# A change to a kernel

A Trainium2 kernel in raw Bass. Each change is traced through the code before it is run; then its result is given, and at the end why.

## The kernel

This version passes the check below. Parts that the changes do not touch are left out, as marked.

~~~python
from contextlib import ExitStack
import numpy as np
import concourse.bass as bass
from concourse import mybir
F32 = mybir.dt.float32
I32 = mybir.dt.int32
F32R = mybir.dt.float32r
BF16 = mybir.dt.bfloat16
ALU = mybir.AluOpType
ACT = mybir.ActivationFunctionType
AX_X = mybir.AxisListType.X
P = 128
HD = 8
NG = 4
SQ = 32
BT = P // SQ
BIG = float(2.0 ** 100)
EPS = 1e-5
def shape_constants(B, S):
    c = np.arange(P)
    one = np.float32
# ... lines 22 to 26 left out
    ang = (np.arange(S, dtype=one)[None, :] * inv[f][:, None]).astype(one)
    sign = np.where(c % HD < 4, -1.0, 1.0).astype(one)[:, None]
    out["rope"] = np.concatenate([np.cos(ang), np.sin(ang) * sign], axis=1).astype(one)
    e, t = c % 8, c // 8
    same = e[:, None] == e[None, :]
    out["same_expert"] = same.astype(one)
# ... lines 33 to 39 stand in the diff
def perceiver_block(nc, x, ctx_in, mask, Wq, bq, Wk, bk, Wv, bv, Wo, bo,
                    w_q, w_k, w_v, w_o, Wg, W1, W2,
                    c_ident, c_head, c_rope, c_same, c_earlier, c_rank, c_head16, c_query, out):
    NB, S, D = x.shape
    S2 = ctx_in.shape[1]
    T = NB * S
    NT = T // P
    KC = (S2 - 1) // P
    E, F = Wg.shape[1], W1.shape[2]
    FC = F // P
    CAP = max(1, T // E)
# ... lines 51 to 68 stand in the diff
        same = sb("same", [P, P])
        earlier = sb("earlier", [P, P])
        rank = sb("rank", [P, 8])
        wq_s = sb("wq_s", [P, P])
        wk_s = sb("wk_s", [P, P])
# ... lines 74 to 81 stand in the diff
        qbias = sb("qbias", [P, 1])
        ones1 = sb("ones1", [1, P])
        sw_q = sb("sw_q", [P, P])
        sw_k = sb("sw_k", [P, NG * HD])
        sw_v = sb("sw_v", [P, NG * HD])
# ... lines 87 to 94 stand in the diff
        stats = sb("stats", [P, NT, 6])
        mv = sb("mv", [P, NT, 2])
# ... lines 97 to 103 stand in the diff
        xn = sb("xn", [P, 2, 4, P])
        xg = sb("xg", [P, 2, 512])
        xt = sb("xt", [P, 4, P])
        KB = sb("KB", [P, 4, BT, NG, SQ])
        VB = sb("VB", [P, 4, BT, NG, HD])
        zero_row = sb("zero_row", [P, P])
        warm = sb("warm", [1, 1])
        thr = sb("thr", [P, 1], I32)
        cross = ExitStack()
# ... lines 113 to 134 stand in the diff
        XH = sb("XH", [P, T], F32R)
        XL = sb("XL", [P, T], F32R)
        QKR = sb("QKR", [P, 4, 2, P])
        QD = sb("QD", [P, 4, BT, 4, SQ])
        SP = sb("SP", [P, 4, BT, P])
        TQ = sb("TQ", [P, 4, 4, P])
        SX = sb("SX", [P, 4, 16, SQ])
        smx = sb("smx", [P, 4, 16])
# ... lines 143 to 152 stand in the diff
        assert NB == P
# ... lines 154 to 179 left out
        dve_c = sem("dve_c")
# ... lines 181 to 188 left out
        x_biased = sem("x_biased")
# ... lines 190 to 202 stand in the diff
        ev_t = sem("ev_t")
        ev_o = sem("ev_o")
        pe_o = sem("pe_o")
        pool_c = sem("pool_c")
        pool_o = sem("pool_o")
        pool_q = sem("pool_q")
        pool_m = sem("pool_m")
        dve_min = sem("dve_min")
        act_exp = sem("act_exp")
        sel_ok = sem("sel_ok")
        ld_last = sem("ld_last")
        ld_ml = sem("ld_ml")
        pe_clt = sem("pe_clt")
        dve_clt = sem("dve_clt")
        pe_vl = sem("pe_vl")
        pe_kl = sem("pe_kl")
        vl_ok = sem("vl_ok")
        klt_ok = sem("klt_ok")
        klb_ok = sem("klb_ok")
        mlb_ok = sem("mlb_ok")
# ... lines 223 to 229 stand in the diff
        m_coef = sem("m_coef")
# ... lines 231 to 295 left out
        block = ctx.enter_context(nc.Block())
        x_tiles = x.rearrange("(i b) s d -> (b s) i d", b=BT)
        out_tiles = out.rearrange("(i b) s d -> (b s) i d", b=BT)
        bits = list(range(29, -1, -1))
# ... lines 300 to 315 stand in the diff
                    if not isinstance(t, int) or 0 <= t - lag < n:
                        body(t - lag, (j - lag) % width)
            fill = width * ((lags + width - 1) // width + 1)
            for t in range(fill):
                step(t, t % width)
# ... lines 321 to 326 left out
        def mm(o, l, r, start=True, stop=True):
            return nc.tensor.matmul(o, l, r, start=start, stop=stop, skip_group_check=True)
        def tr(o, i, n=P):
            return nc.tensor.transpose(o, i, ident[0:n, 0:n])
# ... lines 331 to 336 left out
        N_S = 16 * (len(small_s) + 1 + NG)
        @block.sync
        def _(sp):
            for j in range(NLX):
                n = NT // NLX
# ... lines 342 to 360 stand in the diff
            for g in range(NG):
                sp.dma_start(sw_o[g * 32:(g + 1) * 32, :],
                             w_o.rearrange("(k g d) c -> g k d c", k=NG, g=4)[g]).then_inc(ld_s, 16)
            sp.dma_start(ML[:, :], mask.rearrange("(i b) s k -> (b s) i k", b=BT)[:, :, KEYS],
                         allow_slow_non_contiguous=True).then_inc(ld_ml, 16)
            sp.wait_ge(st_vl, 16)
            for b in range(BT):
# ... lines 368 to 376 stand in the diff
                sp.dma_start(out_tiles[:, bass.ds(g * 4, 4), :], X[:, bass.ds(g * 4, 4), :]).then_inc(st_out, 16)
            for g in range(LATE):
                sp.wait_ge(f_late, (g + 1) * (4 * E))
                store(g)
            with sp.Fori(LATE, NT // 4) as g:
                sp.wait_ge(f_x, (g - (LATE - 1)) * (4 * E))
                store(g)
            sp.wait_ge(st_out, 16 * (NT // 4))
        @block.scalar
        def _(act):
            act.dma_start(CLAST, ctx_in[:, KC * P, :]).then_inc(ld_last, 16)
            for dst, src in small_q:
                act.dma_start(dst[:, :], src).then_inc(ld_q, 16)
            for j, bvec in enumerate((bq, bk, bv)):
                act.dma_start(bias[:, j:j + 1], bvec.rearrange("(c a) -> c a", a=1)).then_inc(ld_q, 16)
            act.dma_start(brow[:, :], bo.rearrange("(a c) -> a c", a=1)).then_inc(ld_q, 16)
            act.wait_ge(warm_ok, 1)
            GX = NT // NLX // 4
            def root(u, h):
                if u % GX == 0:
                    act.wait_ge(n0_std, u // GX + 1)
                    part = std[:, u * 4:(u + GX) * 4]
                    nc.scalar.activation(part, part, ACT.Sqrt).then_inc(n0_rstd, 1)
            def evac_x(u, h):
                act.wait_ge(n0_tr, u + 1)
                wait_reuse(act, n0_q, u - 1)
                nc.scalar.activation(xg[:, h, :], psum[h][:, :], ACT.Copy).then_inc(n0_xt, 1)
            def evac_q(u, h):
                act.wait_ge(n0_q, u + 1)
                nc.scalar.activation(QT[:, bass.ds(u * 512, 512)], psum[2 + h][:, :], ACT.Identity,
                                     bias=qbias[:, :], scale=-SCALE).then_inc(n0_qt, 1)
            for u in range(NT // 4 + 1):
# ... lines 409 to 411 left out
                if u == 1:
# ... lines 413 to 468 stand in the diff
                wait_reuse(act, pe_ra, u - 1)
                nc.scalar.activation(SPREAD[:, j, :, :].rearrange("p i (h d) -> p (i h) d", d=HD),
                                     COEF[:, 0, 4 * u:4 * u + 4, :].rearrange("p i (h a) -> p (i h) a", a=1)
                                     .broadcast_to([P, 64, HD]), ACT.Copy).then_inc(act_spread, 1)
            def evac_inverse(u, j):
                act.wait_ge(pe_ra, u + 1)
                wait_reuse(act, pool_t1, u - 1)
                nc.scalar.activation(RTO[:, j, :], psum[6 + j][:, :], ACT.Copy).then_inc(act_r, 1)
# ... lines 477 to 482 left out
            nc.scalar.activation(W1H[:, :, :], w1_s[:, :, :], ACT.Copy).then_inc(w1_h, 1)
# ... lines 484 to 486 left out
            def centre(t, j):
                wait_reuse(act, a_tr, t - 3)
                nc.scalar.activation(xn[:, 0, j, :], X[:, bass.ds(t, 1), :].rearrange("p a c -> p (a c)"), ACT.Identity,
                                     bias=shift[:, bass.ds(t, 1)], scale=rstd[:, bass.ds(t, 1)]).then_inc(a_xn, 1)
# ... lines 491 to 506 left out
            def own_values(t, j):
                act.wait_ge(a_v, t + 1)
                wait_reuse(act, a_o, t - 3)
                for g in range(NG):
                    rows = slice(g * 32, g * 32 + 32)
# ... lines 512 to 515 left out
            def own_keys(t, j):
                act.wait_ge(a_qk, t + 1)
                wait_reuse(act, a_s, t - 3)
                for g in range(NG):
                    rows = slice(g * 32, g * 32 + 32)
# ... lines 521 to 548 left out
            def keep(i, e):
                act.wait_ge(f_y, i * E + e + 1)
                nc.scalar.activation(KEPT[i][e], psum[4 + e % 2][:, :], ACT.Copy).then_inc(f_keep, 1)
# ... lines 552 to 560 left out
        def _(pool):
# ... lines 562 to 565 left out
            nc.gpsimd.memset(VB[:, :, :, :, :], 0.0).then_inc(zero_ok, 1)
# ... lines 567 to 584 stand in the diff
                    ALU.mult).then_inc(pool_c, 1)
                pool.wait_ge(pool_c, 2 * t + 1)
                nc.gpsimd.tensor_tensor(own[:, :, 0:2], own[:, :, 0:2], own[:, :, 2:4], ALU.add).then_inc(pool_c, 1)
# ... lines 588 to 628 stand in the diff
                wait_reuse(pool, pe_rb, u - 1)
                nc.gpsimd.tensor_tensor(SPREAD[:, 2 + j, :, :].rearrange("p i (h d) -> p (i h) d", d=HD),
                                        VLT[:, 4 * u:4 * u + 4, :].rearrange("p i (h d) -> p (i h) d", d=HD),
                                        COEF[:, 1, 4 * u:4 * u + 4, :].rearrange("p i (h a) -> p (i h) a", a=1)
                                        .broadcast_to([P, 64, HD]), ALU.mult).then_inc(pool_clv, 1)
            def weigh_out(u, j):
                pool.wait_ge(act_r, u + 1)
                wait_reuse(pool, dve_otn, u - 1)
                nc.gpsimd.tensor_tensor(OTP[:, j, :, :].rearrange("p n k -> p (n k)"), OT[:, u * 512:(u + 1) * 512],
                                        RTO[:, j, :], ALU.mult).then_inc(pool_t1, 1)
            pool.wait_ge(pool_o, NT)
            pool.wait_ge(ld_vl, 16 * BT)
# ... lines 641 to 674 left out
        def _(pe):
            pe.wait_ge(ld_q, N_Q)
            pe.wait_ge(ld_last, 16)
            tr(psum[6][:, 0:P], CLAST).then_inc(pe_clt, 1)
            mm(psum[4][0:1, 0:P], bias[:, 2:3], wo_s[:, :]).then_inc(brow_pe, 1)
            pe.wait_ge(ones_ok, 1)
            pe.wait_ge(brow_ok, 1)
            mm(psum[5][:, 0:P], ones1[0:1, :], brow[0:1, :]).then_inc(brow_all, 1)
            def turn_norm(u, h):
                wait_reuse(pe, n0_xt, u - 1)
                for j in range(4):
                    pe.wait_ge(n0_xn, 4 * u + (j + 1))
                    last = tr(psum[h][:, j * P:(j + 1) * P], xn[:, h, j, :])
                last.then_inc(n0_tr, 1)
            def queries(u, h):
                pe.wait_ge(n0_xt, u + 1)
# ... lines 691 to 819 stand in the diff
                last.then_inc(pe_ra, 1)
# ... lines 821 to 827 stand in the diff
                last.then_inc(pe_rb, 1)
            def out_project(u, j):
                pe.wait_ge(dve_otn, u + 1)
                wait_reuse(pe, dve_x1, u - 1)
                for i in range(4):
                    last = mm(psum[2 + j][:, i * P:(i + 1) * P],
# ... lines 834 to 976 left out
        def _(dve):
            V = nc.vector
            chain = [0]
            def link(ins):
                chain[0] += 1
                ins.then_inc(dve_c, 1)
                dve.wait_ge(dve_c, chain[0])
# ... lines 984 to 1012 left out
            for q in range(NLX):
# ... lines 1014 to 1026 left out
                if q == 0:
                    dve.wait_ge(ld_q, N_Q)
                    V.tensor_scalar(qbias[:, :], bias[:, 0:1], -SCALE, None, ALU.mult).then_inc(n0_bias, 1)
                    dve.wait_ge(brow_pe, 1)
                    V.tensor_tensor(brow[:, :], brow[:, :], psum[4][0:1, 0:P], ALU.add).then_inc(brow_ok, 1)
# ... lines 1032 to 1036 left out
            for a in range(2):
                for w, s in ((0, a), (1, 1 - a)):
                    V.tensor_copy(wqk[:, w, :].rearrange("p (h a f) -> p h a f", h=NG * 4, a=2)[:, :, a, :],
                                  qv[:, :, s, :])
                    last = V.tensor_copy(
# ... lines 1042 to 1113 stand in the diff
                dve.wait_ge(pool_t1, u + 1)
                dve.wait_ge(pe_rb, u + 1)
                wait_reuse(dve, pe_x1, u - 1)
                V.tensor_tensor(OTP[:, 2 + j, :, :].rearrange("p n k -> p (n k)"),
                                OTP[:, j, :, :].rearrange("p n k -> p (n k)"), psum[j], ALU.add).then_inc(dve_otn, 1)
            def cross_residual(u, j):
                dve.wait_ge(pe_x1, u + 1)
                xi = X[:, 4 * u:4 * u + 4, :].rearrange("p i c -> p (i c)")
                V.tensor_tensor(xi, xi, psum[2 + j], ALU.add).then_inc(dve_x1, 1)
# ... lines 1123 to 1200 left out
            for k, bit in enumerate(bits):
                V.tensor_scalar(cmpf, prt, thr[:, :].bitcast(F32), 0.0, ALU.is_ge, ALU.add,
                                accum_out=cnt[:, :]).then_inc(t_dve, 1)
# ... lines 1204 to 1212 left out
            V.tensor_scalar(GT[:, :, :].rearrange("p a t -> p (a t)"), prt, thf, 0.0, ALU.is_gt, ALU.add,
                            accum_out=cnt[:, :]).then_inc(t_dve, 1)
            dve.wait_ge(t_pe, 2 + nb)
            link(V.tensor_scalar(need[:, 0:1], psum[7][:, 0:1], -1.0, float(CAP), ALU.mult, ALU.add))
            for a in range(HALVES):
                link(V.tensor_scalar(EQ[:, a, :], PRT[:, a, :], thf, 0.0, ALU.is_equal, ALU.add,
                                     accum_out=tot[:, a:a + 1]))
# ... lines 1220 to 1247 left out
            def add(i, e, outputs, done):
# ... lines 1249 to 1272 left out
def kernel(**inputs):
# ... lines 1274 to 1281 left out
    B, S, D = inputs["x"].shape
# ... lines 1283 to 1291 left out
~~~

## The check

Each version is built for the chip and then run in the instruction-level simulator with its race detector on. The run must end, and the outputs must be finite and agree with the reference within bounds. A version can fail by a data race, a semaphore race, a deadlock, NaN or inf, wrong values, a read of memory that it has not written, or a refusal by the build. The simulator fills memory that was never written with NaN and refuses most reads of bytes that still belong to an earlier tile.

## Change 1, to the kernel above

~~~diff
--- before.py
+++ after.py
@@ -33,7 +33,7 @@
     out["earlier_tile"] = (same & (t[:, None] < t[None, :])).astype(one)
     head = c // HD
     out["head16"] = (head[:, None] == np.arange(16)[None, :]).astype(one)
-    out["same_query"] = (c[:, None] % SQ == c[None, :] % SQ).astype(one)
+    out["same_query"] = (c[:, None] % SQ == np.arange(SQ)[None, :]).astype(one)
     out["rank"] = np.broadcast_to(8.0 - np.arange(8), (P, 8)).astype(one).copy()
     return out
 _CONSTS = ["ident", "headmask", "rope", "same_expert", "earlier_tile", "rank", "head16", "same_query"]
@@ -51,18 +51,17 @@
     assert (D, S, NB % BT, S2 - KC * P, E) == (P, SQ, 0, 1, 8)
     SCALE = 1.0 / float(np.sqrt(np.float32(HD)))
     HALVES = NT // 16
-    NP = NB // 2
     KEYS = KC * P
+    KBL = KEYS // 32
+    NH = 16
     with ExitStack() as ctx:
         def sb(name, shape, dt=F32):
             return ctx.enter_context(nc.sbuf_tensor(name, shape, dt))
         def sem(name):
             return ctx.enter_context(nc.semaphore(name))
-        banks01 = [ctx.enter_context(nc.psum_tensor(f"bank{i}", [P, 512], F32)) for i in range(2)]
         EB = ctx.enter_context(nc.psum_tensor("energy", [P, NG, 512], F32))
-        banks67 = [ctx.enter_context(nc.psum_tensor(f"bank{i}", [P, 512], F32)) for i in (6, 7)]
-        psum = [banks01[0][:, :], banks01[1][:, :]] + [EB[:, k, :] for k in range(NG)] \
-            + [banks67[0][:, :], banks67[1][:, :]]
+        AUX = ctx.enter_context(nc.psum_tensor("aux", [P, 4, 512], F32))
+        psum = [AUX[:, 0, :], AUX[:, 1, :]] + [EB[:, k, :] for k in range(NG)] + [AUX[:, 2, :], AUX[:, 3, :]]
         ident = sb("ident", [P, P])
         headmask = sb("headmask", [P, 4])
         rope = sb("rope", [P, 2, S])
@@ -74,8 +73,8 @@
         wv_s = sb("wv_s", [P, P])
         wo_s = sb("wo_s", [P, P])
         head16 = sb("head16", [P, 16])
-        query = sb("query", [P, P])
-        SEL_Q = sb("SEL_Q", [P, P], BF16)
+        query = sb("query", [P, SQ])
+        SEL_Q = sb("SEL_Q", [P, SQ], BF16)
         bias = sb("bias", [P, 3])
         brow = sb("brow", [1, P])
         BROW = sb("BROW", [P, P])
@@ -87,8 +86,6 @@
         sw_o = sb("sw_o", [P, P])
         wqk = sb("wqk", [P, 4, P])
         wg_s = sb("wg_s", [P, E])
-        w1_s = sb("w1_s", [P, E, F])
-        w2_s = sb("w2_s", [P, E, FC, P])
         X = sb("X", [P, NT, P])
         QT = sb("QT", [P, T])
         OT = sb("OT", [P, T])
@@ -97,7 +94,8 @@
         std = sb("std", [P, NT])
         rstd = sb("rstd", [P, NT])
         shift = sb("shift", [P, NT])
-        STAT = sb("STAT", [P, NT, BT, 2, NG])
+        STAT = sb("STAT", [P, NT, 2, NH])
+        ELAST = sb("ELAST", [P, NT, NH])
         ML = sb("ML", [P, NT], I32)
         MLB = sb("MLB", [P, NT])
         VL = sb("VL", [P, P])
@@ -113,22 +111,22 @@
         def sbc(name, shape, dt=F32):
             return cross.enter_context(nc.sbuf_tensor(name, shape, dt))
         KLT = sbc("KLT", [P, NB])
-        KLB = sbc("KLB", [P, NB, 16])
-        DIFF = sbc("DIFF", [P, 2, 4, NT, NG])
-        MIN = sbc("MIN", [P, 4, NT, NG])
-        TOTAL = sbc("TOTAL", [P, 4, NT, NG])
-        COEF = sbc("COEF", [P, 2, NT, 4 * NG])
+        KLB = sbc("KLB", [P, NB, NH])
+        DIFF = sbc("DIFF", [P, 2, NT, NH])
+        MIN = sbc("MIN", [P, NT, NH])
+        TOTAL = sbc("TOTAL", [P, NT, NH])
+        COEF = sbc("COEF", [P, 2, NT, NH])
         VLT = sbc("VLT", [P, NT, P])
         OC = sbc("OC", [P, 2, BT * P])
-        CX = sbc("CX", [P, 4, 2, KC, P])
-        MK = sbc("MK", [P, 4, 2, KEYS], I32)
-        MZ = sbc("MZ", [P, 4, 2, KEYS], BF16)
-        CT = sbc("CT", [P, 2, 2 * KEYS])
-        KS = sbc("KS", [P, 2, 2 * KEYS])
-        VT = sbc("VT", [P, 4, 2 * KEYS])
+        CX = sbc("CX", [P, 2, BT, KC, P])
+        MK = sbc("MK", [P, 2, BT, KEYS], I32)
+        MZ = sbc("MZ", [P, 2, BT, KEYS], BF16)
+        CT = sbc("CT", [P, 2, BT, KEYS])
+        KS = sbc("KS", [P, 2, BT, KEYS])
+        VT = sbc("VT", [P, 2, KBL, P])
         QB = sbc("QB", [P, 2, BT, 4, SQ])
-        PR = sbc("PR", [P, BT, NG, KEYS])
-        PT = sbc("PT", [P, 2, NG, KEYS])
+        PR = sbc("PR", [P, 2, NG, 2, KEYS])
+        PT = sbc("PT", [P, NH, KBL, SQ])
         cross.close()
         W1H = sb("W1H", [P, E, F], F32R)
         W1L = sb("W1L", [P, E, F], F32R)
@@ -143,10 +141,11 @@
         ssum = sb("ssum", [P, 4, 16])
         sinv = sb("sinv", [P, 4, 16])
         SO = sb("SO", [P, 4, P])
+        w1_s = sb("w1_s", [P, E, F])
+        w2_s = sb("w2_s", [P, E, FC, P])
         SPREAD = TQ
         RTO = xg
         OTP = SX
-        ELAST = DIFF[:, 1, :, :, :]
         CLAST = xt[:, 0, :]
         CLT = xt[:, 1, :]
         v_last = nc.dram_tensor("v_last", (NB, P), F32, kind="Internal").ap()
@@ -190,13 +189,13 @@
         brow_all = sem("brow_all")
         brow_sp = sem("brow_sp")
         n0_bias = sem("n0_bias")
-        ld_ctx = [sem(f"ld_ctx{k}") for k in range(4)]
-        ld_mask = [sem(f"ld_mask{k}") for k in range(4)]
+        ld_ctx = [sem(f"ld_ctx{k}") for k in range(2)]
+        ld_mask = [sem(f"ld_mask{k}") for k in range(2)]
         pe_l = sem("pe_l")
         pe_k = sem("pe_k")
         pe_v = sem("pe_v")
         pe_s = sem("pe_s")
-        pe_t = sem("pe_t")
+        pe_go = sem("pe_go")
         ev_l = sem("ev_l")
         ev_k = sem("ev_k")
         ev_w = sem("ev_w")
@@ -223,7 +222,7 @@
         st_vl = sem("st_vl")
         ld_vl = sem("ld_vl")
         pe_el = sem("pe_el")
-        pe_stat = sem("pe_stat")
+        el_ok = sem("el_ok")
         m_diff = sem("m_diff")
         m_exp = sem("m_exp")
         m_inv = sem("m_inv")
@@ -300,16 +299,16 @@
         def wait_reuse(eng, s, v):
             if not (isinstance(v, int) and v <= 0):
                 eng.wait_ge(s, v)
-        def pair(i, r):
-            return 4 * i + r, r % 4, 2 * i + r // 2
-        def step_range(eng, step):
-            for p in range(8):
-                step(p // 4, p % 4)
-            with eng.Fori(2, NP // 4 - 1) as i:
-                for r in range(4):
-                    step(i, r)
-            for p in range(NP - 4, NP):
-                step(p // 4, p % 4)
+        def tile_range(eng, tile):
+            for t in range(4):
+                tile(t, t % 2)
+            with eng.Fori(2, NT // 2 - 1) as i:
+                for h in range(2):
+                    tile(2 * i + h, h)
+            for t in range(NT - 2, NT):
+                tile(t, t % 2)
+        def static(t):
+            return isinstance(t, int)
         def pipeline(eng, stages, n, width, lags):
             def step(t, j):
                 for lag, body in stages:
@@ -342,19 +341,19 @@
                 sp.dma_start(X[:, j * n:(j + 1) * n, :], x_tiles[:, j * n:(j + 1) * n, :]).then_inc(ld_x[j], 16)
             for dst, src in small_x:
                 sp.dma_start(dst[:, :], src).then_inc(ld_wx, 16)
-            def load_pair(p, k, first):
+            def load_tile(t, i, h, first):
                 if not first:
-                    sp.wait_ge(pe_l, p - 3)
-                for e in range(2):
-                    sp.dma_start(CX[:, k, e, :, :], ctx_in[bass.ds(2 * p + e, 1), 0:KEYS, :]
-                                 .rearrange("a (j p) c -> p (a j) c", p=P)).then_inc(ld_ctx[k], 16)
+                    sp.wait_ge(pe_l, t - 1)
+                for b in range(BT):
+                    sp.dma_start(CX[:, h, b, :, :], ctx_in[bass.ds(BT * t + b, 1), 0:KEYS, :]
+                                 .rearrange("a (j p) c -> p (a j) c", p=P)).then_inc(ld_ctx[h], 16)
                 if not first:
-                    sp.wait_ge(pool_m, p - 3)
-                for e in range(2):
-                    sp.dma_start(MK[:, k, e, :], mask[bass.ds(2 * p + e, 1), :, 0:KEYS]
-                                 .broadcast_to([4, SQ, KEYS])).then_inc(ld_mask[k], 16)
-            for p in range(4):
-                load_pair(p, p, True)
+                    sp.wait_ge(pool_m, t - 1)
+                for b in range(BT):
+                    sp.dma_start(MK[:, h, b, :], mask[bass.ds(BT * t + b, 1), :, 0:KEYS]
+                                 .broadcast_to([4, SQ, KEYS])).then_inc(ld_mask[h], 16)
+            for t in range(2):
+                load_tile(t, 0, t, True)
             for dst, src in small_s:
                 sp.dma_start(dst[:, :], src).then_inc(ld_s, 16)
             sp.dma_start(rope[:, :, :], c_rope.rearrange("p (a s) -> p a s", a=2)).then_inc(ld_s, 16)
@@ -368,9 +367,10 @@
                 sp.dma_start(VLT[b * SQ:(b + 1) * SQ, :, :],
                              v_last.rearrange("(i b a) c -> b a i c", b=BT, a=1)[b].broadcast_to([SQ, NT, P]))\
                     .then_inc(ld_vl, 16)
-            with sp.Fori(1, NP // 4) as i:
-                for k in range(4):
-                    load_pair(i * 4 + k, k, False)
+            with sp.Fori(1, NT // 2) as i:
+                for h in range(2):
+                    load_tile(2 * i + h, i, h, False)
+            sp.wait_ge(ev_o, NT)
             sp.dma_start(w1_s[:, :, :], W1.rearrange("e c f -> c e f")).then_inc(ld_ffn, 16)
             sp.dma_start(w2_s[:, :, :, :], W2.rearrange("e (j f) c -> f e j c", f=P)).then_inc(ld_ffn, 16)
             def store(g):
@@ -413,56 +413,55 @@
                     act.wait_ge(n0_bias, 1)
                 if u:
                     evac_q(u - 1, (u - 1) % 2)
-            def evac_ctx(i, r):
-                p, k, t = pair(i, r)
-                act.wait_ge(pe_l, p + 1)
-                nc.scalar.activation(CT[:, k % 2, :], psum[0][:, :], ACT.Copy).then_inc(ev_l, 1)
-            def evac_k(i, r):
-                p, k, t = pair(i, r)
-                act.wait_ge(pe_k, p + 1)
-                nc.scalar.activation(KS[:, k % 2, :], psum[1][:, :], ACT.Identity, bias=bias[:, 1:2])\
-                    .then_inc(ev_k, 1)
-            def exponents(i, r, g):
-                p, k, t = pair(i, r)
-                act.wait_ge(dve_min, 4 * p + (g + 1))
-                for e in range(2):
-                    b = 2 * (k % 2) + e
-                    nc.scalar.activation(PR[:, b, g, :], EB[:, g, e * KEYS:(e + 1) * KEYS], ACT.Exp,
-                                         bias=STAT[:, bass.ds(t, 1), b, 1, g:g + 1].rearrange("p a g -> p (a g)"),
+            def evac_ctx(t, h):
+                act.wait_ge(pe_l, t + 1)
+                wait_reuse(act, pe_v, t - 1)
+                nc.scalar.activation(CT[:, h, :, :].rearrange("p b k -> p (b k)"),
+                                     AUX[:, 0:2, :].rearrange("p a k -> p (a k)"), ACT.Copy).then_inc(ev_l, 1)
+            def evac_k(t, h):
+                act.wait_ge(pe_k, t + 1)
+                wait_reuse(act, pe_s, 2 * t - 2)
+                nc.scalar.activation(KS[:, h, :, :].rearrange("p b k -> p (b k)"),
+                                     AUX[:, 2:4, :].rearrange("p a k -> p (a k)"), ACT.Identity,
+                                     bias=bias[:, 1:2]).then_inc(ev_k, 1)
+            def evac_values(t, h):
+                act.wait_ge(pe_v, t + 1)
+                wait_reuse(act, pe_o, t - 1)
+                nc.scalar.activation(VT[:, h, :, :].rearrange("p k c -> p (k c)"),
+                                     AUX[:, 0:2, :].rearrange("p a k -> p (a k)"), ACT.Copy).then_inc(ev_w, 1)
+            def exponents(t, s, g):
+                act.wait_ge(dve_min, 4 * (2 * t + s) + (g + 1))
+                if not (static(t) and t < 1):
+                    act.wait_ge(ev_t, 4 * (2 * t + s) + (g - 7))
+                for h in range(2):
+                    n = 4 * g + 2 * s + h
+                    nc.scalar.activation(PR[:, s, g, h, :], EB[:, g, h * KEYS:(h + 1) * KEYS], ACT.Exp,
+                                         bias=STAT[:, bass.ds(t, 1), 1, n:n + 1].rearrange("p a n -> p (a n)"),
                                          scale=-1.0,
-                                         accum_out=STAT[:, bass.ds(t, 1), b, 0, g:g + 1]
-                                         .rearrange("p a g -> p (a g)")).then_inc(act_exp, 1)
-            def evac_out(i, r):
-                q, k, t = pair(i, r)
-                act.wait_ge(pe_o, 2 * q + 2)
-                if not (isinstance(q, int) and q < 4):
-                    act.wait_ge(pool_o, t - 1)
-                half = slice((k % 2) * 2 * P, (k % 2) * 2 * P + 2 * P)
-                nc.scalar.activation(OC[:, (k // 2) % 2, half], psum[6][:, half], ACT.Copy).then_inc(ev_o, 1)
-            def step(i, r):
-                p, k, t = pair(i, r)
-                start = isinstance(p, int)
-                exponents(i, r, 0)
-                exponents(i, r, 1)
-                if not (start and p + 1 >= NP):
-                    evac_k(i, r + 1)
-                exponents(i, r, 2)
-                exponents(i, r, 3)
-                if not (start and p < 2):
-                    evac_out(i, r - 2)
-                if not (start and p + 2 >= NP):
-                    evac_ctx(i, r + 2)
+                                         accum_out=STAT[:, bass.ds(t, 1), 0, n:n + 1]
+                                         .rearrange("p a n -> p (a n)")).then_inc(act_exp, 1)
+            def tile(t, h):
+                if not (static(t) and (t == 0 or t + 1 >= NT)):
+                    evac_k(t + 1, 1 - h)
+                if not (static(t) and t == 0):
+                    evac_values(t, h)
+                for g in range(NG):
+                    exponents(t, 0, g)
+                if not (static(t) and t + 2 >= NT):
+                    evac_ctx(t + 2, h)
+                for g in range(NG):
+                    exponents(t, 1, g)
             nc.scalar.activation(warm[:, :], warm[:, :], ACT.Exp)
             evac_ctx(0, 0)
             evac_k(0, 0)
-            evac_ctx(0, 1)
+            evac_values(0, 0)
+            evac_ctx(1, 1)
+            evac_k(1, 1)
             act.wait_ge(vl_ok, 1)
             act.dma_start(v_last, VL[:, :]).then_inc(st_vl, 16)
-            step_range(act, step)
-            evac_out(NP // 4, -2)
-            act.wait_ge(m_diff, 4)
-            nc.scalar.activation(DIFF[:, :, :, :, :], DIFF[:, :, :, :, :], ACT.Exp).then_inc(m_exp, 1)
-            evac_out(NP // 4, -1)
+            tile_range(act, tile)
+            act.wait_ge(m_diff, 2)
+            nc.scalar.activation(DIFF[:, :, :, :], DIFF[:, :, :, :], ACT.Exp).then_inc(m_exp, 1)
             def spread(u, j):
                 if u % 2 == 0:
                     act.wait_ge(m_coef, u + 1)
@@ -567,18 +566,17 @@
             pool.wait_ge(ld_wx, N_X)
             pool.wait_ge(n0_qt, NT // 4)
             nc.gpsimd.tensor_scalar(SEL_Q[:, :], query[:, :], BIG, None, ALU.mult).then_inc(sel_ok, 1)
-            def queries_by_head(t, k, first):
-                if not first:
-                    pool.wait_ge(pe_s, 2 * t - 2)
+            def queries_by_head(t, k):
+                wait_reuse(pool, pe_s, 2 * t - 2)
                 nc.gpsimd.tensor_tensor(
                     QB[:, k, :, :, :],
                     QT[:, bass.ds(t * P, P)].rearrange("p (b a q) -> p b a q", b=BT, a=1).broadcast_to([P, BT, 4, SQ]),
                     headmask[:, :].rearrange("p (a h c) -> p a h c", a=1, c=1).broadcast_to([P, BT, 4, SQ]),
                     ALU.mult).then_inc(pool_q, 1)
-            def masked_keys(k):
+            def masked_keys(t, k):
                 nc.gpsimd.tensor_scalar(MZ[:, k, :, :], MK[:, k, :, :], 0.0, None, ALU.is_equal).then_inc(pool_m, 1)
             def keep_own(t, k):
-                pool.wait_ge(ev_o, 2 * t + 2)
+                pool.wait_ge(ev_o, t + 1)
                 own = OC[:, k, :].rearrange("p (b h q) -> p b h q", b=BT, h=4)
                 nc.gpsimd.tensor_tensor(
                     own, own, headmask[:, :].rearrange("p (a h c) -> p a h c", a=1, c=1).broadcast_to([P, BT, 4, SQ]),
@@ -588,41 +586,38 @@
                 pool.wait_ge(pool_c, 2 * t + 2)
                 nc.gpsimd.tensor_tensor(OT[:, bass.ds(t * P, P)].rearrange("p (b q) -> p b q", b=BT),
                                         own[:, :, 0], own[:, :, 1], ALU.add).then_inc(pool_o, 1)
-            def tile(i, h, first):
-                t = 2 * i + h
-                for e in range(2):
-                    pool.wait_ge(ld_mask[2 * h + e], 32 * i + 32)
-                queries_by_head(t, h, first)
-                for e in range(2):
-                    masked_keys(2 * h + e)
-                if not (isinstance(t, int) and t < 3):
-                    keep_own(t - 3, (h + 1) % 2)
-            tile(0, 0, True)
-            tile(0, 1, True)
+            def tile(t, i, k):
+                pool.wait_ge(ld_mask[k], 16 * BT * i + 16 * BT)
+                queries_by_head(t, k)
+                masked_keys(t, k)
+                if not (static(t) and t < 3):
+                    keep_own(t - 3, 1 - k)
+            tile(0, 0, 0)
+            tile(1, 0, 1)
+            pool.wait_ge(klt_ok, 1)
+            nc.gpsimd.tensor_tensor(
+                KLB[:, :, :], KLT[:, :].rearrange("p (n a) -> p n a", a=1).broadcast_to([P, NB, NH]),
+                head16[:, :].rearrange("p (a h) -> p a h", a=1).broadcast_to([P, NB, NH]), ALU.mult)\
+                .then_inc(klb_ok, 1)
+            pool.wait_ge(ld_ml, 16)
+            nc.gpsimd.tensor_scalar(MLB[:, :], ML[:, :], 0.0, BIG, ALU.is_equal, ALU.mult).then_inc(mlb_ok, 1)
+            tile(2, 1, 0)
+            tile(3, 1, 1)
             pool.wait_ge(brow_sp, 1)
             nc.gpsimd.tensor_tensor(X[:, :, :], X[:, :, :],
                                     BROW[:, :].rearrange("p (a c) -> p a c", a=1).broadcast_to([P, NT, P]),
                                     ALU.add).then_inc(x_biased, 1)
-            tile(1, 0, False)
-            tile(1, 1, False)
-            pool.wait_ge(klt_ok, 1)
-            nc.gpsimd.tensor_tensor(
-                KLB[:, :, :], KLT[:, :].rearrange("p (n a) -> p n a", a=1).broadcast_to([P, NB, 16]),
-                head16[:, :].rearrange("p (a h) -> p a h", a=1).broadcast_to([P, NB, 16]), ALU.mult)\
-                .then_inc(klb_ok, 1)
-            pool.wait_ge(ld_ml, 16)
-            nc.gpsimd.tensor_scalar(MLB[:, :], ML[:, :], 0.0, BIG, ALU.is_equal, ALU.mult).then_inc(mlb_ok, 1)
             with pool.Fori(2, NT // 2) as i:
                 for k in range(2):
-                    tile(i, k, False)
+                    tile(2 * i + k, i, k)
             for t in range(NT - 3, NT):
                 keep_own(t, t % 2)
             def coefficients(c):
                 cs = slice(8 * c, 8 * c + 8)
                 pool.wait_ge(m_inv, c + 1)
                 for w in range(2):
-                    nc.gpsimd.tensor_tensor(COEF[:, w, cs, :].rearrange("p i (g k) -> p k i g", g=NG),
-                                            DIFF[:, w, :, cs, :], TOTAL[:, :, cs, :], ALU.mult).then_inc(m_coef, 1)
+                    nc.gpsimd.tensor_tensor(COEF[:, w, cs, :], DIFF[:, w, cs, :], TOTAL[:, cs, :], ALU.mult)\
+                        .then_inc(m_coef, 1)
             def last_values(u, j):
                 if u % 2 == 0:
                     pool.wait_ge(m_coef, u + 2)
@@ -691,129 +686,108 @@
                 wait_reuse(pe, n0_qt, u - 1)
                 mm(psum[2 + h][:, :], wq_s[:, :], xg[:, h, :]).then_inc(n0_q, 1)
             pipeline(pe, [(0, turn_norm), (1, queries)], NT // 4, 2, 2)
-            def ctx_transpose(i, r):
-                p, k, t = pair(i, r)
-                pe.wait_ge(ld_ctx[k], 32 * (i + r // 4) + 32)
-                wait_reuse(pe, ev_w, p)
-                for e in range(2):
+            def ctx_transpose(t, i, h):
+                pe.wait_ge(ld_ctx[h], 16 * BT * i + 16 * BT)
+                if static(t) and t < 3:
+                    wait_reuse(pe, ev_w, min(t, 1))
+                    wait_reuse(pe, ev_l, t)
+                else:
+                    pe.wait_ge(ev_o, t - 2)
+                for b in range(BT):
                     for j in range(KC):
-                        col = (e * KC + j) * P
-                        last = tr(psum[0][:, col:col + P], CX[:, k, e, j, :])
+                        col = ((b % 2) * KC + j) * P
+                        last = tr(AUX[:, b // 2, col:col + P], CX[:, h, b, j, :])
                 last.then_inc(pe_l, 1)
-            def keys(i, r):
-                p, k, t = pair(i, r)
-                pe.wait_ge(ev_l, p + 1)
-                wait_reuse(pe, ev_t, 4 * p - 8)
-                mm(psum[1], wk_s[:, :], CT[:, k % 2, :]).then_inc(pe_k, 1)
-            def values(i, r):
-                p, k, t = pair(i, r)
-                pe.wait_ge(ev_l, p + 1)
-                for c in range(2 * KC):
-                    last = mm(psum[0][:, c * P:(c + 1) * P], CT[:, k % 2, c * P:(c + 1) * P], wv_s[:, :])
+            def keys(t, h):
+                pe.wait_ge(ev_l, t + 1)
+                if static(t) and t < 3:
+                    wait_reuse(pe, ev_k, t)
+                else:
+                    pe.wait_ge(ev_o, t - 2)
+                for a in range(2):
+                    last = mm(AUX[:, 2 + a, :], wk_s[:, :],
+                              CT[:, h, 2 * a:2 * a + 2, :].rearrange("p b k -> p (b k)"))
+                last.then_inc(pe_k, 1)
+            def values(t, h):
+                pe.wait_ge(ev_l, t + 1 if static(t) and (t == 0 or t + 1 >= NT) else t + 2)
+                for k in range(KBL):
+                    for b in range(BT):
+                        last = mm(AUX[32 * b:32 * b + 32, k // 4, (k % 4) * P:(k % 4 + 1) * P],
+                                  CT[:, h, b, 32 * k:32 * k + 32], wv_s[:, :])
                 last.then_inc(pe_v, 1)
-            def energies(i, r):
-                p, k, t = pair(i, r)
-                pe.wait_ge(pool_m, p + 1)
-                wait_reuse(pe, act_exp, 8 * p)
-                for g in range(NG):
-                    rows = slice(32 * g, 32 * g + 32)
-                    mm(EB[:, g, :], SEL_Q[rows, :], MZ[rows, k, :, :].rearrange("p e k -> p (e k)"), stop=False)
-                pe.wait_ge(ev_k, p + 1)
-                if k % 2 == 0:
-                    pe.wait_ge(pool_q, t + 1)
-                for e in range(2):
+            def energies(t, s, h):
+                pe.wait_ge(pool_m, t + 1)
+                pe.wait_ge(ev_k, t + 1)
+                pe.wait_ge(pool_q, t + 1)
+                wait_reuse(pe, act_exp, 8 * (2 * t + s))
+                pe.sem_inc(pe_go, 1)
+                for b in range(BT):
                     for g in range(NG):
                         rows = slice(32 * g, 32 * g + 32)
-                        cols = slice(e * KEYS, (e + 1) * KEYS)
-                        last = mm(EB[:, g, cols],
-                                  QB[rows, (k // 2) % 2, 2 * (k % 2) + e, :, :].rearrange("p h q -> p (h q)"),
-                                  KS[rows, k % 2, cols], start=False)
+                        mm(EB[32 * b:32 * b + 32, g, :].rearrange("p (a k) -> p a k", a=2), SEL_Q[rows, :],
+                           MZ[rows, h, b:b + 1, :].broadcast_to([32, 2, KEYS]), stop=False)
+                for a in range(2):
+                    for b in range(BT):
+                        for g in range(NG):
+                            rows = slice(32 * g, 32 * g + 32)
+                            last = mm(EB[32 * b:32 * b + 32, g, a * KEYS:(a + 1) * KEYS],
+                                      QB[rows, h, b, 2 * s + a, :], KS[rows, h, b, :], start=False)
                 last.then_inc(pe_s, 1)
-            def turn(i, r, c):
-                p, k, t = pair(i, r)
-                half, e = c % 2, c // 2
-                b = 2 * (k % 2) + e
-                pe.wait_ge(act_exp, 8 * p + (4 * half + e + 3))
-                if c == 1:
-                    wait_reuse(pe, ev_k, NP if isinstance(p, int) and p + 2 >= NP else p + 3)
-                else:
-                    wait_reuse(pe, ev_t, 4 * p + c - 1)
-                for w in range(2):
-                    for j in range(KC):
-                        col = (w * KC + j) * P
-                        last = tr(psum[1 if c % 2 else 7][:, col:col + P], PR[:, b, 2 * half + w, j * P:(j + 1) * P])
-                last.then_inc(pe_t, 1)
-            def attend(i, r):
-                p, k, t = pair(i, r)
-                pe.wait_ge(ev_t, 4 * p + 4)
-                pe.wait_ge(ev_w, p + 1)
-                wait_reuse(pe, ev_o, p)
-                for e in range(2):
-                    b = 2 * (k % 2) + e
-                    for j in range(KC):
+            def attend(t, h):
+                pe.wait_ge(ev_w, min(t + 2, NT) if static(t) else t + 2)
+                pe.wait_ge(ev_k, min(t + 3, NT) if static(t) else t + 3)
+                pe.wait_ge(ev_t, 8 * t + 8)
+                pe.sem_inc(pe_go, 1)
+                for k in range(KBL):
+                    for b in range(BT):
+                        rows = slice(32 * b, 32 * b + 32)
                         for g in range(NG):
-                            c = (e * KC + j) * P + 32 * g
-                            last = mm(psum[6][32 * g:32 * g + 32, b * P:(b + 1) * P], VT[:, k, c:c + 32],
-                                      PT[:, e, g, j * P:(j + 1) * P], start=(j == 0), stop=(j == KC - 1))
-                    last.then_inc(pe_o, 1)
+                            last = mm(AUX[32 * g:32 * g + 32, b, 0:P], VT[rows, h, k, 32 * g:32 * g + 32],
+                                      PT[rows, 4 * g:4 * g + 4, k, :], start=(k == 0), stop=(k == KBL - 1))
+                last.then_inc(pe_o, 1)
             def last_energies():
                 pe.wait_ge(klb_ok, 1)
-                pe.wait_ge(ev_w, NP)
                 for t in range(NT):
                     for b in range(BT):
                         n = t * BT + b
-                        last = mm(psum[0][32 * b:32 * b + 32, 16 * t:16 * t + 16], QT[:, n * SQ:(n + 1) * SQ],
+                        last = mm(AUX[32 * b:32 * b + 32, 2, 16 * t:16 * t + 16], QT[:, n * SQ:(n + 1) * SQ],
                                   KLB[:, n, :])
                 last.then_inc(pe_el, 1)
-            def step(i, r):
-                p, k, t = pair(i, r)
-                start = isinstance(p, int)
-                if not (start and p >= NP):
-                    energies(i, r)
-                if not (start and p < 2):
-                    attend(i, r - 2)
-                if not (start and p + 1 >= NP):
-                    keys(i, r + 1)
-                turned = not (start and not 0 <= p - 1 < NP)
-                if turned:
-                    turn(i, r - 1, 0)
-                if not (start and p + 1 >= NP):
-                    values(i, r + 1)
-                if turned:
-                    turn(i, r - 1, 1)
-                    turn(i, r - 1, 2)
-                if not (start and p + 2 >= NP):
-                    ctx_transpose(i, r + 2)
-                if turned:
-                    turn(i, r - 1, 3)
+            def tile(t, h):
+                energies(t, 0, h)
+                if not (static(t) and t == 0):
+                    attend(t - 1, 1 - h)
+                if not (static(t) and t + 2 >= NT):
+                    ctx_transpose(t + 2, t // 2 + 1 if static(t) else (t - h) // 2 + 1, h)
+                if static(t) and t == 3:
+                    last_energies()
+                energies(t, 1, h)
+                if static(t) and t == 3:
+                    pe.wait_ge(el_ok, 1)
+                if not (static(t) and t + 2 >= NT):
+                    keys(t + 2, h)
+                if not (static(t) and t + 1 >= NT):
+                    values(t + 1, 1 - h)
             pe.wait_ge(n0_qt, NT // 4)
             pe.wait_ge(brow_sp, 1)
             pe.wait_ge(sel_ok, 1)
             pe.wait_ge(ld_wx, N_X)
-            ctx_transpose(0, 0)
+            ctx_transpose(0, 0, 0)
             pe.wait_ge(dve_clt, 1)
-            mm(psum[7][:, 0:P], CLT, wv_s[:, :]).then_inc(pe_vl, 1)
-            mm(psum[6][:, 0:P], wk_s[:, :], CLT).then_inc(pe_kl, 1)
+            mm(psum[4][:, 0:P], CLT, wv_s[:, :]).then_inc(pe_vl, 1)
+            mm(psum[5][:, 0:P], wk_s[:, :], CLT).then_inc(pe_kl, 1)
             keys(0, 0)
             values(0, 0)
-            ctx_transpose(0, 1)
+            ctx_transpose(1, 0, 1)
+            keys(1, 1)
             pe.wait_ge(vl_ok, 1)
             pe.wait_ge(klt_ok, 1)
-            step_range(pe, step)
-            last_energies()
-            step(NP // 4, 0)
-            pe.wait_ge(act_exp, 4 * NB)
-            for k in range(4):
-                for b in range(BT):
-                    last = mm(psum[2 + k][32 * b:32 * b + 32, 0:NT * 2 * NG],
-                              ident[32 * k:32 * k + 32, 32 * k:32 * k + 32],
-                              STAT[32 * k:32 * k + 32, :, b, :, :].rearrange("p i s g -> p i (s g)"))
-            last.then_inc(pe_stat, 1)
-            step(NP // 4, 1)
+            tile_range(pe, tile)
+            attend(NT - 1, 1)
             def turn_inverse(u, j):
                 pe.wait_ge(act_spread, u + 1)
                 if u < 2:
-                    pe.wait_ge(ev_o, NP)
+                    pe.wait_ge(ev_o, NT)
                 wait_reuse(pe, act_r, u - 1)
                 for i in range(4):
                     last = tr(psum[6 + j][:, i * P:(i + 1) * P], SPREAD[:, j, i, :])
@@ -821,7 +795,7 @@
             def turn_last(u, j):
                 pe.wait_ge(pool_clv, u + 1)
                 if u < 2:
-                    pe.wait_ge(ev_t, 4 * NP)
+                    pe.wait_ge(ev_o, NT)
                 wait_reuse(pe, dve_otn, u - 1)
                 for i in range(4):
                     last = tr(psum[j][:, i * P:(i + 1) * P], SPREAD[:, 2 + j, i, :])
@@ -1042,72 +1016,55 @@
                         wqk[:, 2 + w, :].rearrange("p (k g a f) -> p k g a f", k=NG, g=4, a=2)[:, :, :, a, :],
                         kv[:, :, :, s, :].broadcast_to([P, NG, 4, 4]))
             last.then_inc(wqk_ok, 1)
-            def key_minimum(i, r, g):
-                p, k, t = pair(i, r)
-                b = 2 * (k % 2)
+            def key_minimum(t, s, g):
                 if g == 0:
-                    dve.wait_ge(pe_s, p + 1)
-                V.tensor_reduce(STAT[:, bass.ds(t, 1), b:b + 2, 1, g:g + 1].rearrange("p a b g -> p (a b g)"),
-                                EB[:, g, :].rearrange("p (e k) -> p e k", e=2), AX_X, ALU.min).then_inc(dve_min, 1)
-            def evac_values(i, r):
-                p, k, t = pair(i, r)
-                dve.wait_ge(pe_v, p + 1)
-                V.tensor_copy(VT[:, k, :], psum[0]).then_inc(ev_w, 1)
-            def evac_turned(i, r, c):
-                p, k, t = pair(i, r)
-                dve.wait_ge(pe_t, 4 * p + (c + 1))
-                half = c % 2
-                V.tensor_copy(PT[:, c // 2, 2 * half:2 * half + 2, :].rearrange("p g k -> p (g k)"),
-                              psum[1 if c % 2 else 7]).then_inc(ev_t, 1)
-            def step(i, r):
-                p, k, t = pair(i, r)
-                start = isinstance(p, int)
-                if not (start and p >= NP):
+                    dve.wait_ge(pe_s, 2 * t + (s + 1))
+                n = 4 * g + 2 * s
+                V.tensor_reduce(STAT[:, bass.ds(t, 1), 1, n:n + 2].rearrange("p a n -> p (a n)"),
+                                EB[:, g, :].rearrange("p (h k) -> p h k", h=2), AX_X, ALU.min).then_inc(dve_min, 1)
+            def evac_out(t, h):
+                dve.wait_ge(pe_o, t + 1)
+                wait_reuse(dve, pool_o, t - 1)
+                V.tensor_copy(OC[:, h, :].rearrange("p (b n) -> p b n", b=BT), AUX[:, :, 0:P]).then_inc(ev_o, 1)
+            def turn(t, s, g):
+                dve.wait_ge(act_exp, 8 * (2 * t + s) + 2 * (g + 1))
+                if s == 0 and g == 0:
+                    wait_reuse(dve, pe_o, t)
+                n = 4 * g + 2 * s
+                V.transpose(PT[:, n:n + 2, :, :].rearrange("p n k q -> p (n k q)"),
+                            PR[:, s, g, :, :].rearrange("p h k -> p (h k)")).then_inc(ev_t, 1)
+            def tile(t, h):
+                for s in range(2):
+                    if s == 1 and static(t) and t == 3:
+                        keep_last_energies()
                     for g in range(NG):
-                        key_minimum(i, r, g)
-                turned = not (start and p < 1)
-                if turned:
-                    evac_turned(i, r - 1, 0)
-                if not (start and p + 1 >= NP):
-                    evac_values(i, r + 1)
-                if turned:
-                    for c in range(1, 4):
-                        evac_turned(i, r - 1, c)
+                        key_minimum(t, s, g)
+                    if s == 0 and not (static(t) and t == 0):
+                        evac_out(t - 1, 1 - h)
+                    for g in range(NG):
+                        turn(t, s, g)
+            def over_heads(v):
+                return v.rearrange("p (i a) -> p i a", a=1).broadcast_to([P, NT, NH])
+            def keep_last_energies():
+                dve.wait_ge(pe_el, 1)
+                dve.wait_ge(mlb_ok, 1)
+                V.tensor_tensor(ELAST[:, :, :], AUX[:, 2, :].rearrange("p (i n) -> p i n", n=NH),
+                                over_heads(MLB[:, :]), ALU.add).then_inc(el_ok, 1)
             dve.wait_ge(pe_vl, 1)
-            V.tensor_copy(VL[:, :], psum[7][:, 0:P]).then_inc(vl_ok, 1)
+            V.tensor_copy(VL[:, :], psum[4][:, 0:P]).then_inc(vl_ok, 1)
             dve.wait_ge(pe_kl, 1)
-            V.tensor_scalar(KLT[:, :], psum[6][:, 0:P], bias[:, 1:2], None, ALU.add).then_inc(klt_ok, 1)
-            evac_values(0, 0)
-            step_range(dve, step)
-            step(NP // 4, 0)
-            dve.wait_ge(pe_el, 1)
-            dve.wait_ge(mlb_ok, 1)
-            stat = EB[:, :, 0:NT * 2 * NG].rearrange("p k (i s g) -> p k i s g", i=NT, s=2)
-            for k in range(4):
-                V.tensor_tensor(ELAST[:, k, :, :],
-                                psum[0].rearrange("p (i g k) -> p k i g", i=NT, g=NG)[:, k],
-                                MLB[:, :].rearrange("p (i a) -> p i a", a=1).broadcast_to([P, NT, NG]),
-                                ALU.add).then_inc(dve_c, 1)
-            chain[0] += 4
-            dve.wait_ge(dve_c, chain[0])
-            dve.wait_ge(pe_stat, 1)
-            for k in range(4):
-                V.tensor_tensor(MIN[:, k, :, :], stat[:, k, :, 1, :], ELAST[:, k, :, :], ALU.min).then_inc(dve_c, 1)
-            chain[0] += 4
-            dve.wait_ge(dve_c, chain[0])
-            V.tensor_tensor(ELAST, MIN[:, :, :, :], ELAST, ALU.subtract)
-            for k in range(4):
-                last = V.tensor_tensor(DIFF[:, 0, k, :, :], MIN[:, k, :, :], stat[:, k, :, 1, :], ALU.subtract)
-                last.then_inc(m_diff, 1)
+            V.tensor_scalar(KLT[:, :], psum[5][:, 0:P], bias[:, 1:2], None, ALU.add).then_inc(klt_ok, 1)
+            tile_range(dve, tile)
+            dve.wait_ge(act_exp, 16 * NT)
+            link(V.tensor_tensor(MIN[:, :, :], STAT[:, :, 1, :], ELAST[:, :, :], ALU.min))
+            V.tensor_tensor(DIFF[:, 1, :, :], MIN[:, :, :], ELAST[:, :, :], ALU.subtract).then_inc(m_diff, 1)
+            V.tensor_tensor(DIFF[:, 0, :, :], MIN[:, :, :], STAT[:, :, 1, :], ALU.subtract).then_inc(m_diff, 1)
+            evac_out(NT - 1, 1)
             dve.wait_ge(m_exp, 1)
-            for k in range(4):
-                V.tensor_tensor(TOTAL[:, k, :, :], DIFF[:, 0, k, :, :], stat[:, k, :, 0, :], ALU.mult)\
-                    .then_inc(dve_c, 1)
-            chain[0] += 4
-            dve.wait_ge(dve_c, chain[0])
-            link(V.tensor_tensor(TOTAL[:, :, :, :], TOTAL[:, :, :, :], DIFF[:, 1, :, :, :], ALU.add))
+            link(V.tensor_tensor(TOTAL[:, :, :], DIFF[:, 0, :, :], STAT[:, :, 0, :], ALU.mult))
+            link(V.tensor_tensor(TOTAL[:, :, :], TOTAL[:, :, :], DIFF[:, 1, :, :], ALU.add))
             def invert(c):
-                part = TOTAL[:, :, 8 * c:8 * c + 8, :]
+                part = TOTAL[:, 8 * c:8 * c + 8, :]
                 V.reciprocal(part, part).then_inc(m_inv, 1)
             dve.wait_ge(x_biased, 1)
             def add_last(u, j):
~~~

### Trace

1. Diff, in order.
- `same_query` becomes [P,SQ]; `query` and `SEL_Q` shrink to [P,32].
- PSUM becomes `EB` (4 banks) plus `AUX` (4 banks); `psum[0],[1],[6],[7]` are AUX 0 to 3.
- `w1_s`, `w2_s` move behind `SO`; `STAT`, `ELAST`, `DIFF`, `MIN`, `TOTAL` go head-wise. `CX`, `MK`, `MZ`, `CT`, `KS`, `VT`, `PR`, `PT` go per tile.
- Semaphores: `pe_t`, `pe_stat` go; `pe_go`, `el_ok` come; `ld_ctx`, `ld_mask` have two each.
- `tile_range` replaces `step_range`.
- SP loads tiles; FFN weights wait on `ev_o`.
- ACT: `evac_ctx`, `evac_k`, `evac_values`, `exponents`.
- Pool: per-tile order, earlier KLB and MLB.
- PE: `values`, `energies`, `attend`, `last_energies`, `tile` rewritten, along with the waits of `turn_inverse` and `turn_last`.
- DVE: minimum, `evac_out`, `V.transpose`, merge.

2. Constants: NB=128, S=32, T=4096, NT=32. One bank per two KEYS blocks gives KEYS=256, KC=2, KBL=8. Trips: t=0..3 static, `Fori(2, 15)` covers 4..29, then 30 and 31 static. Every tile appears once.

3. Space. The new cross region is 41472 bytes up to and including `OC`, then CX 8192, MK 8192, MZ 4096, CT 8192, KS 8192, VT 8192, QB 4096, PR 16384, PT 16384: 123392. The lasting buffers add to 87528 (X, QT, OT 49152; KB 8192; STAT 4096; ELAST 2048; the rest small). The total is 210920 against about 208 KiB usable, less than 2 KiB spare, so it fits while cross sets the peak. F is not printed. With F=256 the later region ends at 105216 and with F=512 at 137984; in the latter case the old version was larger than the new one. Allocations in the left-out lines cannot be added. PSUM is 4+4 banks.

4. Does moved `w1_s` land on live bytes? With F=256 it covers QB and PR bytes; with F=512 it covers PR and PT. SP waits `ev_o` >= 32, which follows `attend(31)`, which waited for all `ev_t`. Those buffers have no later readers. Closed. SPREAD and OTP are written after `m_coef`, which follows `evac_out(31)` on DVE.

5. Tiling of PE. `energies` uses row tile g only in EB bank g, column tile b in quadrant b. The mask product starts all 512 columns of each bank and quadrant; the key products add with `start=False`. `attend` uses row tile b only in AUX bank b, with column tile g. No two row tiles share a bank, the case the Trainium skill's PSUM page warns of. Its accumulation is k=0 start, then k=1..7, one group per bank and quadrant. `V.transpose` works in 32x32 blocks, giving PT[32b+kk, n, k, q], matching VT rows 32b+kk of block k. The moving operand there is [32,4,32] against 128 output columns, equal in count; the Trainium skill does not say that shapes must agree.

6. First trips. `ctx_transpose(0)`; `keys(0)` waits `ev_l` 1; `values(0)` waits `ev_l` 1; `ctx_transpose(1)` waits `ev_w` 1; `keys(1)` waits `ev_l` 2 and `ev_k` 1. ACT runs ctx0, k0, values0, ctx1, k1: same order, no cycle. In tile(0), `ctx_transpose(2)` waits `ev_l` 2, `keys(2)` waits `ev_l` 3, and `values(1)` waits `ev_l` 3, so the ctx2 read of AUX 0,1 is over. In tile(1), `attend(0)` waits `ev_w` 2, `ev_k` 3, `ev_t` 8, all reachable.

7. Reuse counts. PR: `ev_t` >= 4(2t+s)+g-7 is exactly turn(t-1,s,g). PT: `pe_o` >= t before turn(t,0,0). KS: `pe_s` >= 2t-2. MZ and QB: `pe_s` >= 2t-2 precedes both Pool writes. VT: `pe_o` >= t-1. OC: `pool_o` >= t-1. CX reload: `pe_l` >= t-1. All cover the user two tiles back, or the previous one for PT.

8. `last_energies` in tile(3) writes AUX 2 after `ctx_transpose(5)` waited `ev_o` 3, so `evac_out(2)` has read it. DVE then makes `el_ok`, and `keys(5)` comes behind PE's wait on it. KLB is made by Pool before its tile 2, `pool_o` 1 comes from its tile 3, and no cycle closes.

9. Middle trip, t=10. `attend(9)` writes all four AUX banks; `ctx_transpose(12)` waits `ev_o` >= 10, which is `evac_out(9)`; `keys(12)` waits the same; `values(11)` waits `ev_l` >= 13, the read of ctx12. Thus the protection of AUX 0,1 against `evac_out(9)` rests on `ctx_transpose` and `keys`.

10. Last trips. What protects them at t=30, where `if not (static(t) and t + 2 >= NT)` skips both? PE issues `energies(30,0)`, `attend(29)`, `energies(30,1)`, `values(31)`. The last waits only `t + 1 if static(t) and (t == 0 or t + 1 >= NT)`, that is `ev_l` >= 32, already met by the ctx31 read of tile(29). DVE in tile(30) does four `key_minimum(30,0,g)`, then `evac_out(29)`, which reads `AUX[:, :, 0:P]`, banks 0 and 1 included. `values(31)` writes columns 0..511 of those two banks.

11. Does `energies(30,1)` order it indirectly? It waits `pool_m` 31, `ev_k` 31, `pool_q` 31, `act_exp` >= 488. The 488 is the last of exponents(30,0), which needs `dve_min` up to 244 and `ev_t` up to 236. `dve_min` 244 is posted by the minimum just before `evac_out(29)`, and 236 is turn(29,0,3); neither implies `ev_o` 30. The Pool waits reach only `queries_by_head(30)` and `masked_keys(30)`, which follow keep_own(26). `ev_k` 31 is older too. No path leads from the `evac_out(29)` read to PE. The Trainium skill's PSUM page says engines must be guarded by bank and quadrant; here no such wait exists.

12. Remaining end: `attend(30)` waits `ev_t` 248, later than `evac_out(29)` on DVE; `attend(31)` waits 256, later than `evac_out(30)`. Those are ordered. The merge waits `act_exp` 512 and `m_exp`, and `turn_inverse` waits `ev_o` 32.

13. Forecast: waits complete and layouts agree, yet `values(31)` against `evac_out(29)` on AUX banks 0 and 1 is unordered in every run. The expected first failure is a data race.

Verdict before the run: it fails with a data race (chance of passing: 16 in 100).

### Result

The version failed with a data race.

~~~text
PsumBankConflict: PSUM bank conflict (core 0): PE WRITE(aux) and the earlier DVE READ(aux) both use PSUM bank 4, partitions 0-31, and nothing orders them: the earlier instruction is DVE instruction #626 and engine PE is only synchronized with DVE instructions through #625.
Prior Instruction I-8165 : DVE TensorCopy wait:S[pool_o]>=28 out=[dt.float32@OC_set+512:[[1024, 128], [1, 512]]] in=[dt.float32@aux_set:[[2048, 128], [512, 4], [1, 128]]]  update:S[ev_o]++1
Current Instruction I-4608 :  PE Matmult wait:S[ev_l]>=32 out=[dt.float32@aux_set:[[2048, 32], [1, 128]]] in=[dt.float32@wv_s_set:[[128, 128], [1, 128]], dt.float32@CT_set+1024:[[2048, 128], [1, 32]]] start_tensor_calc=True stop_tensor_calc=True tile_size=(128, 32) tile_position=(0, 0) 
~~~

## Trying a fix

Steps 10 and 11 found this fault. The DVE read with `pool_o` >= 28 is `evac_out(29)`; the PE write with `ev_l` >= 32 is `values(31)`, its bank 4 being AUX 0. Missing is a wait for `ev_o` 30, needed only at this skipped-transpose end.

~~~diff
--- before.py
+++ after.py
@@ -710,4 +710,6 @@
                 last.then_inc(pe_k, 1)
             def values(t, h):
+                if static(t) and t + 1 >= NT:
+                    pe.wait_ge(ev_o, t - 1)
                 pe.wait_ge(ev_l, t + 1 if static(t) and (t == 0 or t + 1 >= NT) else t + 2)
                 for k in range(KBL):
~~~

At t=31 the wait asks for `ev_o` 30, which `evac_out(29)` posts itself. Its needs, `pe_o` 30 and `pool_o` 28, come from `attend(29)` and Pool tile 30, both independent of `values(31)`, so no cycle closes. `evac_out(30)` needs the later `attend(30)`, so its increment follows the wait. The remaining risk is a fault hidden behind this one, in the merge or where the moved FFN weights meet left-out code. Chance of passing: 84 in 100.

The patched version passed the check.

The run confirms that the patched version passes this check; it was not run on a chip. The patch cures the fault: the wait orders `evac_out(29)` before `values(31)` by the reader's own increment, and gives up nothing of the change, only the unsafe overlap of those two. The guard applies at t=31 alone, and the printed lines show no second place that needs it.

## Why change 1 failed

The rule that decides the case comes from the message and the PSUM page that step 11 names: two engines on one bank and quadrant need an ordering between them. In tiles 1 to 29 `ctx_transpose(t + 2, ...)` and `keys(t + 2, h)` supplied it; in tile 0 no `evac_out` has yet been issued.

A run on a chip could also go wrong (not run): the page says an overlap raises PSUM_COLLISION with wrong reads, and an early matmul would overwrite unread attention output.

The trace in hindsight. The right cause was reached in steps 10 and 11, before any run. The last sentence of step 7 is wrong on one buffer: the wait for `PR` names `turn(t-1,s,g)`, so `PR`, like `PT`, is guarded against its user in the previous tile. The count itself is right.

Step 3 holds on a recount. The printed lasting buffers, `stats` included, add to 87528, and with 123392 to 210920, which leaves less than 2 KiB. At F=512 the printed buffers give a peak of 225832 before, set by the old cross region, and 225512 after. Both exceed the usable space of about 208 KiB, so of the two values in step 3 the passing kernel allows only F=256.

The build went through and the patched version passed, which settles for this check the doubts on space and on the `[32,4,32]` operand. No second fault was named.

To carry over. When stages share a buffer and an ordering wait sits in a neighbouring stage, check every first or last trip where that stage is skipped. See whether a wait that remains, directly or through another engine, still comes after the last reader.
